# A change to a kernel

A Trainium2 kernel in raw Bass. Each change is traced through the code before it is run; then its result is given, and at the end why.

## The inputs

From the reference program:

~~~python
kernel_name = 'mk_prb_d2_jaxref_r8_3534d8'
~~~

The reference program's inputs, by name, type and shape:

~~~text
L0_attn_inputs: float32 [8, 1024, 128]
L0_attn_key_param_tokens: float32 [512, 128]
L0_attn_value_param_tokens: float32 [512, 128]
L0_ffn_norm_scale: float32 [128]
L0_ffn_wg: float32 [128, 16]
L0_ffn_bg: float32 [16]
L0_ffn_w1: float32 [16, 128, 256]
L0_ffn_b1: float32 [16, 256]
L0_ffn_w2: float32 [16, 128, 128]
L0_ffn_b2: float32 [16, 128]
L1_attn_Wq: float32 [128, 128]
L1_attn_Wk: float32 [128, 128]
L1_attn_Wv: float32 [128, 128]
L1_attn_Wb: float32 [128, 4]
L1_attn_conv_q_w: float32 [128, 1, 4]
L1_attn_conv_k_w: float32 [128, 1, 4]
L1_attn_conv_v_w: float32 [128, 1, 4]
L1_attn_rms_w: float32 [32]
L1_attn_Wo: float32 [128, 128]
L1_ffn_w_gate: float32 [352, 128]
L1_ffn_w_up: float32 [352, 128]
L1_ffn_w_down: float32 [128, 352]
~~~

## The kernel

This version passes the check below. Parts that the changes do not touch are left out, as marked.

~~~python
import math
from contextlib import ExitStack
import numpy as np
import concourse.bass as bass
from concourse import mybir
F32 = mybir.dt.float32
F32R = mybir.dt.float32r
BF16 = mybir.dt.bfloat16
I32 = mybir.dt.int32
ALU = mybir.AluOpType
ACT = mybir.ActivationFunctionType
AX = mybir.AxisListType.X
P = 128
BATCH, SEQ, DIM = 8, 1024, 128
TOKENS = BATCH * SEQ
TILE = 512
SUBS = TILE // P
TILES = TOKENS // TILE
NSUB = TOKENS // P
PARAMS = 512
PC = PARAMS // P
EXPERTS, TOPK = 16, 4
LIMIT, ALPHA = 7.0, 1.702
GLU_LIMIT = LIMIT / (1.0 + math.exp(-ALPHA * LIMIT))
EPS = 1e-5
HEADS, HD = 4, 32
TAPS = 4
CH = 32
FFN = 352
FP4 = 16
FCH = [(0, 128), (128, 128), (256, 96)]
GROUP = 128
GROUPS = SEQ // GROUP
NCH = BATCH * GROUP // CH
EXPONENT = 0x7F800000
FP4_MAGIC = 1.5 * 2.0 ** 23 * 0.5
FP4_SHIFT = 2.0 ** 22
FP4_ONE = 1.0 + 2.0 ** -19
class Chain:
    def __init__(self, eng, sem, base):
        self.eng, self.sem, self.base, self.n = eng, sem, base, 0
    def step(self, ins):
        self.n += 1
        ins.then_inc(self.sem, 1)
        self.eng.wait_ge(self.sem, self.base + self.n)
def wait_free(eng, sem, t, per_tile, depth=2):
    if isinstance(t, int) and t < depth:
        return
    eng.wait_ge(sem, (t - (depth - 1)) * per_tile)
def wait_landed(eng, sems, t, u, per_tile):
    eng.wait_ge(sems[u], (t // 2 + 1) * per_tile)
def wait_sent(eng, sems, t, u, per_tile):
    if isinstance(t, int) and t < 2:
        return
    eng.wait_ge(sems[u], (t // 2) * per_tile)
# ... lines 56 to 64 stand in the diff
                stage(s - lag, (s - lag) % 2)
    for s in range(first):
        straight(s)
    with eng.Fori(first // 2, tiles // 2) as i:
        for u in range(2):
            for lag, stage in stages:
                stage(2 * i + (u - lag), (u - lag) % 2)
    for s in range(tiles, tiles + most):
        straight(s)
FP4_STEPS = 8
def fp4(eng, chain, x, out, inv, scale, tmp, groups):
    blocks = "p (g k) -> p g k"
    spread = lambda a: a.unsqueeze(2).to_broadcast([a.shape[0], groups, FP4])
    v = lambda a: a.rearrange(blocks, k=FP4)
    chain.step(eng.tensor_reduce(scale, v(x), AX, ALU.max, apply_absolute_value=True))
    chain.step(eng.tensor_scalar(scale, scale, 1.0 / 6.0, 1e-12, ALU.mult, ALU.max))
    chain.step(eng.reciprocal(inv, scale))
    chain.step(eng.tensor_tensor(v(out), v(x), spread(inv), ALU.mult))
    chain.step(eng.tensor_scalar(tmp.bitcast(I32), out.bitcast(I32), EXPONENT, None, ALU.bitwise_and))
    chain.step(eng.tensor_scalar(tmp, tmp, 1.0, FP4_MAGIC, ALU.max, ALU.mult))
    chain.step(eng.tensor_tensor(out, out, tmp, ALU.add))
    chain.step(eng.tensor_tensor(out, out, tmp, ALU.subtract))
    return eng.tensor_tensor(v(out), v(out), spread(scale), ALU.mult)
FP4_SCALE_STEPS, FP4_ROUND_STEPS = 4, 2
def fp4_scale(eng, chain, x, out, inv, scale, groups):
    v = lambda a: a.rearrange("p (g k) -> p g k", k=FP4)
    chain.step(eng.tensor_reduce(scale, v(x), AX, ALU.max, apply_absolute_value=True))
    chain.step(eng.tensor_scalar(scale, scale, 1.0 / 6.0, 1e-12, ALU.mult, ALU.max))
    chain.step(eng.reciprocal(inv, scale))
    chain.step(eng.tensor_scalar(scale, scale, -1.0, None, ALU.mult))
    return eng.tensor_tensor(v(out), v(x), inv.unsqueeze(2).to_broadcast([inv.shape[0], groups, FP4]), ALU.mult)
def fp4_round(eng, chain, x, over, neg_scale, groups):
    v = x.rearrange("p (g k) -> p g k", k=FP4)
    chain.step(eng.scalar_tensor_tensor(x, over, FP4_SHIFT * FP4_ONE, x, ALU.add, ALU.add))
    chain.step(eng.scalar_tensor_tensor(x, over, FP4_SHIFT * FP4_ONE, x, ALU.add, ALU.subtract))
    return eng.tensor_tensor(v, v, neg_scale.unsqueeze(2).to_broadcast([neg_scale.shape[0], groups, FP4]), ALU.mult)
def broadcast_rows(ap, rows):
    return ap.rearrange("(a n) -> a n", a=1).to_broadcast([rows, ap.shape[0]])
def two_blocks_kernel(nc, x, key, value, norm_scale, wg, bg, w1, b1, w2, b2,
                      Wq, Wk, Wv, Wb, conv_q, conv_k, conv_v, rms_w, Wo, w_gate, w_up, w_down, out):
    with ExitStack() as ctx:
        def keep(name, shape, dt=F32):
            return ctx.enter_context(nc.sbuf_tensor(name, shape, dt))
        def scratch(name, shape, dt=F32):
            return nc.dram_tensor(name, shape, dt, kind="Internal").ap()
        w = dict(
# ... lines 111 to 115 left out
            gram_wg=keep("gram_wg", [P, DIM + EXPERTS]),
            bg=keep("bg_rows", [P, EXPERTS]),
            w1=keep("w1s", [P, EXPERTS, 2, DIM]),
            w2=keep("w2s", [P, EXPERTS, DIM]),
            b1=keep("b1s", [P, 2, EXPERTS]),
            b2=keep("b2s", [48, 3, DIM], BF16),
            sel=keep("sel", [48, EXPERTS, P], BF16),
# ... lines 123 to 142 left out
        with ExitStack() as front:
            def hold(name, shape, dt=F32):
                return front.enter_context(nc.sbuf_tensor(name, shape, dt))
            f = dict(
                xmT=hold("xmT", [P, TOKENS]),
                logits=hold("logits", [P, NSUB, EXPERTS]),
                top=hold("top", [P, NSUB, 8]),
# ... lines 150 to 159 left out
def setup_pass(nc, w, x, key, value, norm_scale, wg, bg, w1, b1, w2, b2,
               Wq, Wk, Wv, Wb, conv_q, conv_k, conv_v, rms_w, Wo, w_gate, w_up, w_down):
    with ExitStack() as ctx:
# ... lines 163 to 167 left out
        w1_raw = sb("w1_raw", [P, EXPERTS, 2 * DIM])
        b1_raw = sb("b1_raw", [EXPERTS, 2 * DIM])
# ... lines 170 to 172 left out
        wg_raw = sb("wg_raw", [P, EXPERTS])
# ... lines 174 to 191 left out
        chain_sem, turned, taken = sem("setup_chain"), sem("setup_turned"), sem("setup_taken")
# ... lines 193 to 202 left out
        def _(block):
# ... lines 204 to 219 left out
            def _(act):
                for i, m in enumerate((Wq, Wk, Wv)):
                    act.dma_start(qkv_raw[:, i, :], m).then_inc(act_loaded, 16)
                for i, m in enumerate((conv_q, conv_k, conv_v)):
# ... lines 224 to 231 left out
                for i, m in enumerate((w_gate, w_up)):
                    for c, (at, n) in enumerate(FCH):
# ... lines 234 to 239 left out
            def _(pool):
# ... lines 241 to 247 left out
                for r in range(3):
                    fill.step(pool.affine_select(out=w["sel"][:, :, :], in_=w["sel"][:, :, :], compare_op=ALU.not_equal,
                                       fill=1.0, base=-16 * r, pattern=[[-1, EXPERTS], [0, P]],
                                       channel_multiplier=1))
                for h in range(HEADS):
                    rows = slice(HD * h, HD * h + HD)
                    fill.step(pool.affine_select(out=w["upper"][rows, 0, :], in_=w["upper"][rows, 0, :],
                                       compare_op=ALU.is_gt, fill=0.0, base=0, pattern=[[1, CH]],
# ... lines 256 to 267 left out
            def _(dve):
# ... lines 269 to 275 left out
                chain.step(dve.tensor_scalar(diff[:, :], var[:, :], EPS, None, ALU.add))
                dve.tensor_copy(tmp[:, :], diff[:, :]).then_inc(to_root, 1)
                dve.wait_ge(rooted, 1)
                chain.step(dve.reciprocal(w["rs"][:, :], diff[:, :]))
                chain.step(dve.tensor_tensor(tmp[:, :], var[:, :], w["rs"][:, :], ALU.mult))
                chain.step(dve.tensor_tensor(tmp[:, :], tmp[:, :], w["rs"][:, :], ALU.mult))
                dve.tensor_scalar(tmp[:, :], tmp[:, :], EPS, None, ALU.add).then_inc(to_root, 1)
                dve.wait_ge(rooted, 2)
                chain.step(dve.reciprocal(var[:, :], diff[:, :]))
                chain.step(dve.tensor_tensor(w["rr"][:, :], var[:, :], w["rs"][:, :], ALU.mult))
                chain = Chain(dve, chain_sem, 0)
# ... lines 287 to 296 left out
                dve.tensor_copy(w["ident16"][:, :], w["ident"][:, :]).then_inc(chain_sem, 1)
                chain.n += 1
                for s in range(2):
                    dve.tensor_scalar(w["w1"][:, :, s, :], w1_split[:, :, s, :], scale_col[:, 0:1], None,
                                      ALU.mult).then_inc(chain_sem, 1)
                    chain.n += 1
                dve.tensor_scalar(w["gram_wg"][:, DIM:], wg_raw[:, :], scale_col[:, 0:1], None,
                                  ALU.mult).then_inc(chain_sem, 1)
                chain.n += 1
                chain.step(dve.tensor_copy(w["b2"][:, 0, :], b2_raw[:, :]))
                chain.step(dve.tensor_tensor(b2_rest[:, :], b2_raw[:, :], w["b2"][:, 0, :], ALU.subtract))
                chain.step(dve.tensor_copy(w["b2"][:, 1, :], b2_rest[:, :]))
                chain.step(dve.tensor_tensor(b2_rest[:, :], b2_rest[:, :], w["b2"][:, 1, :], ALU.subtract))
# ... lines 310 to 314 left out
                for c, (at, n) in enumerate(FCH):
# ... lines 316 to 321 left out
                dve.tensor_copy(w["b1"][:, 0, :], ps[2][:, 0:EXPERTS]).then_inc(taken, 1)
                dve.tensor_scalar(w["b1"][:, 1, :], ps[2][:, EXPERTS:2 * EXPERTS], 1.0, None,
                                  ALU.add).then_inc(taken, 1)
                dve.wait_ge(taken, 9)
            @block.tensor
            def _(pe):
# ... lines 328 to 330 left out
                for i in range(2):
                    for c, (at, n) in enumerate(FCH):
# ... lines 333 to 335 left out
                for c, (at, n) in enumerate(FCH):
# ... lines 337 to 347 left out
                for s in range(2):
                    mm = pe.transpose(ps[2][:, EXPERTS * s:EXPERTS * s + EXPERTS], b1_split[:, s, :],
                                      ident[0:EXPERTS, 0:EXPERTS])
# ... lines 351 to 356 left out
def variance(dve, chain, st, mean, var, diff, tmp):
    me, m2e, mo, m2o = (st[:, :, k] for k in (1, 2, 4, 5))
    chain.step(dve.tensor_tensor(mean[:, :], me, mo, ALU.add))
    chain.step(dve.tensor_scalar(mean[:, :], mean[:, :], 0.5, None, ALU.mult))
    chain.step(dve.tensor_tensor(diff[:, :], me, mo, ALU.subtract))
    chain.step(dve.scalar_tensor_tensor(out=diff[:, :], in0=diff[:, :], scalar=0.25, in1=diff[:, :], op0=ALU.mult,
                                        op1=ALU.mult))
    chain.step(dve.tensor_tensor(tmp[:, :], m2e, m2o, ALU.add))
    chain.step(dve.scalar_tensor_tensor(out=var[:, :], in0=tmp[:, :], scalar=1.0 / DIM, in1=diff[:, :],
                                        op0=ALU.mult, op1=ALU.add))
def turn_pass(nc, w, f):
    with ExitStack() as ctx:
# ... lines 369 to 376 left out
        lg = [sb(f"lg{i}", [P, SUBS, EXPERTS]) for i in range(2)]
        top = [sb(f"top8_{i}", [P, SUBS, 8]) for i in range(2)]
# ... lines 379 to 389 left out
        chain_sem, pre, acc_done, lg_done = sem("turn_chain"), sem("turn_pre"), sem("acc_done"), sem("lg_done")
# ... lines 391 to 394 left out
        def _(block):
            @block.vector
            def _(dve):
                dve.tensor_scalar(one_rs[:, :], w["rs"][:, :], 1.0, None, ALU.add).then_inc(pre, 1)
# ... lines 399 to 401 left out
                def centre(t, u):
# ... lines 403 to 405 left out
                    for j in range(SUBS):
                        col = SUBS * t + j
                        dve.tensor_scalar(xm[u][:, j, :], acc[:, bass.ds(col, 1), :].rearrange("p a d -> p (a d)"),
                                          w["mean"][:, bass.ds(col, 1)], w["rr"][:, bass.ds(col, 1)],
                                          ALU.subtract, ALU.mult).then_inc(xm_ready, 1)
                def norms(t, u):
                    chain = Chain(dve, chain_sem, t * CHAIN)
# ... lines 413 to 415 left out
                    z = zl[u][:, :, 0:2 * (DIM + EXPERTS)].rearrange("p a (b k) -> p a b k", b=2)
                    for a in range(2):
# ... lines 418 to 420 left out
                        dve.tensor_tensor(lg[u][:, 2 * a:2 * a + 2, :], z[:, a, :, DIM:],
                                          w["bg"][:, :].unsqueeze(1).to_broadcast([P, 2, EXPERTS]),
                                          ALU.add).then_inc(z_read, 1)
                    dve.wait_ge(z_read, 4 * (t + 1))
                    dve.tensor_reduce(l2[u][:, :], zx[u][:, :, :], AX, ALU.add).then_inc(l2_ready, 1)
                    for j in range(SUBS):
                        last = dve.max(top[u][:, j, :], lg[u][:, j, :])
                    chain.step(last)
                    dve.tensor_copy(f["logits"][:, bass.ds(SUBS * t, SUBS), :], lg[u][:, :, :]).then_inc(lg_done, 1)
                    chain.step(dve.tensor_copy(f["top"][:, bass.ds(SUBS * t, SUBS), :], top[u][:, :, :]))
                def scale(t, u):
                    chain = Chain(dve, scale_chain, t)
                    dve.wait_ge(rooted, t + 1)
                    chain.step(dve.reciprocal(inv[u][:, :], root[u][:, :]))
                    wait_free(dve, s_turned, t, 1)
                    dve.scalar_tensor_tensor(out=xs[u][:, :, :], in0=xm[u][:, :, :], scalar=float(PARAMS) ** 0.5,
                                             in1=inv[u][:, :].unsqueeze(2).to_broadcast([P, SUBS, DIM]),
                                             op0=ALU.mult, op1=ALU.mult).then_inc(xs_ready, 1)
                sweep(dve, TILES, [(0, centre), (1, norms), (1, scale)])
                dve.wait_ge(lg_done, TILES)
            @block.scalar
            def _(act):
# ... lines 443 to 463 left out
                sweep(act, TILES, [(2, keep_s), (0, keep_m), (0, static_copy), (1, take_root), (0, residual)])
                act.wait_ge(acc_done, NSUB)
                act.wait_ge(s_kept, TILES)
            @block.tensor
            def _(pe):
                def turn_m(t, u):
                    pe.wait_ge(xm_ready, (t + 1) * SUBS)
                    wait_free(pe, m_kept, t, 1)
                    wait_free(pe, m_static, t, 1)
                    for j in range(SUBS):
                        mm = pe.transpose(tr[u][:, P * j:P * j + P], xm[u][:, j, :], w["ident"][:, :])
                    mm.then_inc(m_turned, 1)
                def project_z(t, u):
                    pe.wait_ge(m_static, t + 1)
                    wait_free(pe, z_read, t, 4)
                    n = DIM + EXPERTS
                    for j in range(SUBS):
                        mm = pe.matmul(zl[u][:, j // 2, (j % 2) * n:(j % 2) * n + n], mT[u][:, P * j:P * j + P],
                                       w["gram_wg"][:, :], start=True, stop=True)
                    mm.then_inc(z_ready, 1)
                def turn_s(t, u):
                    pe.wait_ge(xs_ready, t + 1)
                    wait_free(pe, s_kept, t, 1)
                    for j in range(SUBS):
                        mm = pe.transpose(trs[u][:, P * j:P * j + P], xs[u][:, j, :], w["ident"][:, :])
                    mm.then_inc(s_turned, 1)
                sweep(pe, TILES, [(0, turn_m), (0, project_z), (1, turn_s)])
def tokens_pass(nc, w, f):
    with ExitStack() as ctx:
        def sb(name, shape, dt=F32):
            return ctx.enter_context(nc.sbuf_tensor(name, shape, dt))
        def sem(name):
            return ctx.enter_context(nc.semaphore(name))
        gel = [sb(f"gel{i}", [P, PC, TILE]) for i in range(2)]
        full = [P, NSUB, EXPERTS]
        above, ties, cum, cum2 = sb("above", full), sb("ties", full), sb("cum", full), sb("cum2", full)
        room = sb("room", [P, NSUB])
        parts = sb("parts", [P, NSUB, 48], BF16)
        part_tile = [sb(f"part_tile{i}", [P, SUBS, 48], BF16) for i in range(2)]
        ps_w = [ctx.enter_context(nc.psum_tensor(f"tok_w{i}", [P, TILE], F32)) for i in range(4)]
        ps_o = [ctx.enter_context(nc.psum_tensor(f"tok_o{i}", [P, SUBS, DIM], F32)) for i in range(2)]
        ps_g = [ctx.enter_context(nc.psum_tensor(f"tok_g{i}", [48, TILE], BF16)) for i in range(2)]
        scored, gelued, mixed, added = sem("scored"), sem("gelued"), sem("mixed"), sem("tok_added")
        chain_sem, exped, to_exp, parted = sem("gate_chain"), sem("gate_exped"), sem("gate_to_exp"), sem("parted")
        part_copied, g_turned, g_kept, passed = sem("part_copied"), sem("g_turned"), sem("g_kept"), sem("tok_passed")
        acc, logits, top = w["acc"], f["logits"], f["top"]
        @nc_block(nc)
        def _(block):
            @block.vector
            def _(dve):
# ... lines 514 to 546 stand in the diff
                       .then_inc(part_copied, 1)
                def keep_g(t, u):
                    dve.wait_ge(g_turned, t + 1)
                    dve.tensor_copy(f["gateT"][:, bass.ds(TILE * t, TILE)], ps_g[u][:, :]).then_inc(g_kept, 1)
                def add(t, u):
# ... lines 552 to 569 stand in the diff
                    for c in range(PC):
                        if not (isinstance(t, int) and t == 0):
                            pe.wait_ge(gelued, (t - 1) * PC + c + 1)
                        pe.matmul(ps_w[c][:, :], w["keyT"][:, P * c:P * c + P],
                                  f["xsT"][:, bass.ds(TILE * t, TILE)], start=True, stop=True).then_inc(scored, 1)
                def turn_gates(t, u):
                    wait_free(pe, g_kept, t, 1)
                    wait_before_product(pe, passed, part_copied, t + 1)
                    for j in range(SUBS):
                        mm = pe.transpose(ps_g[u][:, P * j:P * j + P], part_tile[u][:, j, :], w["ident16"][:, :])
                    mm.then_inc(g_turned, 1)
                def mix(t, u):
                    pe.wait_ge(gelued, (t + 1) * PC)
                    wait_free(pe, added, t, 1)
                    for j in range(SUBS):
                        for c in range(PC):
# ... lines 586 to 592 stand in the diff
            return ctx.enter_context(nc.sbuf_tensor(name, shape, dt))
        def sem(name):
            return ctx.enter_context(nc.semaphore(name))
        prod = [sb(f"prod{i}", [P, TILE]) for i in range(2)]
        b_raw = [sb(f"b_raw{i}", [P, TILE]) for i in range(2)]
        b_clip = [sb(f"b_clip{i}", [P, TILE]) for i in range(2)]
        glu_a = [sb(f"glu_a{i}", [P, TILE]) for i in range(2)]
        w1_hi = sb("w1_hi", [P, EXPERTS, 2, DIM], F32R)
        w1_lo = sb("w1_lo", [P, EXPERTS, 2, DIM], F32R)
        x_hi = [sb(f"x_hi{i}", [P, TILE], F32R) for i in range(2)]
        x_lo = [sb(f"x_lo{i}", [P, TILE], F32R) for i in range(2)]
        w1_hi_ready, w1_lo_ready = sem("w1_hi_ready"), sem("w1_lo_ready")
        x_hi_ready, x_lo_ready = sem("x_hi_ready"), sem("x_lo_ready")
        hid = [sb(f"hid{i}", [P, TILE]) for i in range(4)]
        gates = sb("gate_tile", [48, TILE], BF16)
        ps_a = [ctx.enter_context(nc.psum_tensor(f"moe_a{i}", [P, TILE], F32)) for i in range(2)]
        ps_b = [ctx.enter_context(nc.psum_tensor(f"moe_b{i}", [P, TILE], F32)) for i in range(2)]
        ps_g = [ctx.enter_context(nc.psum_tensor(f"moe_g{i}", [P, TILE], F32)) for i in range(2)]
        ps_y = ctx.enter_context(nc.psum_tensor("moe_y", [P, SUBS, DIM], F32))
        up_a, up_b, gate_up, passed = sem("up_a"), sem("up_b"), sem("gate_up"), sem("ex_passed")
        b_copied, b_cut, a_glu = sem("b_copied"), sem("b_cut"), sem("a_glu")
        multiplied, weighted, down, added = sem("multiplied"), sem("weighted"), sem("down"), sem("moe_added")
        gates_copied, biased, counted = sem("gates_copied"), sem("biased"), sem("moe_counted")
        acc = w["acc"]
        E = EXPERTS
        def before(t, e, k):
            if e >= k:
                return t, e - k
            return None if isinstance(t, int) and t == 0 else (t - 1, e - k + E)
        def tiles(step, tail, eng):
            def tile(t, u, more=True):
                for e in range(E):
                    step(t, u, e, more)
            tile(0, 0)
            tile(1, 1)
            with eng.Fori(1, TILES // 2 - 1) as i:
                for u in range(2):
                    tile(2 * i + u, u)
            tile(TILES - 2, 0)
            tile(TILES - 1, 1, False)
            tail()
        @nc_block(nc)
        def _(block):
            @block.tensor
            def _(pe):
                def up(t, parity, e):
# ... lines 639 to 646 left out
                    if isinstance(t, int) and t == 0:
# ... lines 648 to 660 left out
                def down_proj(t, e):
                    pe.wait_ge(weighted, t * E + e + 1)
                    if e == 0 and not (isinstance(t, int) and t == 0):
# ... lines 664 to 669 left out
                def bias(t):
                    pe.wait_ge(gates_copied, t + 1)
                    for j in range(SUBS):
                        for r in range(3):
                            mm = pe.matmul(ps_y[:, j, :], gates[:, P * j:P * j + P], w["b2"][:, r, :],
                                           start=False, stop=False, skip_group_check=True)
                    mm.then_inc(biased, 1)
                def step(t, parity, e, more):
                    up(t, parity, e)
                    if before(t, e, 3):
                        down_proj(*before(t, e, 3))
                    if before(t, e, 1):
                        gate(*before(t, e, 1))
                    if e == 8:
                        bias(t)
                def tail():
                    down_proj(TILES - 1, E - 3)
                    gate(TILES - 1, E - 1)
                    down_proj(TILES - 1, E - 2)
                    down_proj(TILES - 1, E - 1)
                tiles(step, tail, pe)
            @block.scalar
            def _(act):
                def split(e):
                    act.activation(w1_hi[:, e, :, :], w["w1"][:, e, :, :], ACT.Copy).then_inc(w1_hi_ready, 1)
                def split_tile(t, parity):
                    if not (isinstance(t, int) and t < 2):
# ... lines 697 to 699 left out
                def step(t, parity, e, more):
                    u = e % 2
                    n = t * E + e
                    if isinstance(t, int) and t == 0 and e + 2 < E:
                        split(e + 2)
                    if e == 9 and more:
                        split_tile(t + 1, 1 - parity)
                    act.wait_ge(up_a, n + 1)
                    if before(t, e, 2):
                        act.wait_ge(multiplied, n - 1)
                    act.activation(glu_a[u][:, :], ps_a[u][:, :], ACT.Gelu_apprx_sigmoid,
                                   bias=w["b1"][:, 0, e:e + 1]).then_inc(a_glu, 1)
                    act.wait_ge(up_b, n + 1)
                    if before(t, e, 2):
                        act.wait_ge(b_cut, n - 1)
                    act.activation(b_raw[u][:, :], ps_b[u][:, :], ACT.Identity, bias=w["b1"][:, 1, e:e + 1])\
                       .then_inc(b_copied, 1)
                    if e == 4:
                        if not (isinstance(t, int) and t == 0):
                            act.wait_ge(biased, t)
                        act.activation(gates[:, :], f["gateT"][:, bass.ds(TILE * t, TILE)], ACT.Copy)\
                           .then_inc(gates_copied, 1)
# ... lines 722 to 724 left out
                tiles(step, lambda: None, act)
            @block.vector
            def _(dve):
# ... lines 728 to 750 left out
                def add(t):
                    dve.wait_ge(down, (t + 1) * E)
                    row = acc[:, bass.ds(SUBS * t, SUBS), :]
                    dve.tensor_tensor(row, row, ps_y[:, :, :], ALU.add).then_inc(added, 1)
                def split(e):
                    dve.wait_ge(w1_hi_ready, e + 1)
                    dve.tensor_tensor(w1_lo[:, e, :, :], w["w1"][:, e, :, :], w1_hi[:, e, :, :], ALU.subtract)\
                       .then_inc(w1_lo_ready, 1)
                def split_tile(t, parity):
                    if not (isinstance(t, int) and t < 2):
                        dve.wait_ge(up_b, (t - 1) * E)
                    dve.wait_ge(x_hi_ready, t + 1)
                    dve.tensor_tensor(x_lo[parity][:, :], f["xmT"][:, bass.ds(TILE * t, TILE)], x_hi[parity][:, :],
                                      ALU.subtract).then_inc(x_lo_ready, 1)
# ... lines 765 to 770 left out
                def step(t, parity, e, more):
                    if isinstance(t, int) and t == 0 and e + 2 < E:
                        split(e + 2)
                    if e == 6 and not (isinstance(t, int) and t == 0):
                        count(t - 1)
                    if e == 11 and more:
                        split_tile(t + 1, 1 - parity)
                    if before(t, e, 1):
                        cut_b(*before(t, e, 1))
                    if before(t, e, 2):
                        weigh(*before(t, e, 2))
                    if before(t, e, 1):
                        multiply(*before(t, e, 1))
                    if e == 3 and not (isinstance(t, int) and t == 0):
                        add(t - 1)
                def tail():
                    cut_b(TILES - 1, E - 1)
                    weigh(TILES - 1, E - 2)
                    multiply(TILES - 1, E - 1)
                    weigh(TILES - 1, E - 1)
                    add(TILES - 1)
                    count(TILES - 1)
# ... lines 793 to 796 left out
                tiles(step, tail, dve)
def project_pass(nc, w, kept):
    with ExitStack() as ctx:
# ... lines 800 to 811 left out
        QG = TILE // FP4
# ... lines 813 to 826 left out
        chain_sem, to_root, rooted_all = sem("prj_chain"), sem("prj_to_root"), sem("prj_rooted")
# ... lines 828 to 837 left out
        def _(block):
# ... lines 839 to 843 left out
            def _(dve):
                chain = Chain(dve, chain_sem, 0)
                variance(dve, chain, w["st"], mean, var, diff, tmp)
                dve.tensor_scalar(tmp[:, :], var[:, :], EPS, None, ALU.add).then_inc(to_root, 1)
                dve.wait_ge(rooted_all, 1)
                chain.step(dve.reciprocal(rs[:, :], diff[:, :]))
# ... lines 850 to 852 left out
                spread = lambda a: a[:, :].unsqueeze(2).to_broadcast([P, QG, FP4])
                def quant_max(t, u):
                    dve.wait_ge(xn_ready, (t + 1) * SUBS)
                    if not (isinstance(t, int) and t == 0):
                        dve.wait_ge(xq_ready, t)
                    dve.tensor_reduce(q_scale[:, :], xn[u][:, :, :].rearrange(groups, k=FP4), AX, ALU.max,
# ... lines 859 to 863 left out
                def quant_invert(t, u):
                    dve.wait_ge(quant_chain, 4 * t + 2)
                    dve.reciprocal(q_inv[:, :], q_scale[:, :]).then_inc(quant_chain, 1)
                    dve.wait_ge(quant_chain, 4 * t + 3)
                    dve.tensor_scalar(q_scale[:, :], q_scale[:, :], -1.0, None, ALU.mult).then_inc(quant_chain, 1)
                def quant_divide(t, u):
                    dve.wait_ge(quant_chain, 4 * t + 3)
                    wait_free(dve, q_turned, t, 1)
                    dve.tensor_tensor(xq[u][:, :, :].rearrange(groups, k=FP4),
                                      xn[u][:, :, :].rearrange(groups, k=FP4), spread(q_inv), ALU.mult)\
                       .then_inc(xq_scaled, 1)
                def quant_add(t, u):
                    dve.wait_ge(q_over_ready, t + 1)
                    x = xq[u][:, :, :].rearrange(flat)
                    dve.scalar_tensor_tensor(x, q_over[:, :], FP4_SHIFT * FP4_ONE, x, ALU.add, ALU.add)\
                       .then_inc(round_chain, 1)
                def quant_subtract(t, u):
                    dve.wait_ge(round_chain, 2 * t + 1)
                    x = xq[u][:, :, :].rearrange(flat)
                    dve.scalar_tensor_tensor(x, q_over[:, :], FP4_SHIFT * FP4_ONE, x, ALU.add, ALU.subtract)\
                       .then_inc(round_chain, 1)
                def quant_multiply(t, u):
# ... lines 886 to 888 left out
                    dve.tensor_tensor(x, x, spread(q_scale), ALU.mult).then_inc(xq_ready, 1)
# ... lines 890 to 897 left out
                def heads_turn(t, u):
# ... lines 899 to 901 left out
                    if not (isinstance(t, int) and t == 0):
# ... lines 903 to 907 left out
                def heads_sum(k):
                    def stage(t, u):
                        dve.wait_ge(squared, 2 * t + k + 1)
                        dve.tensor_reduce(n2[:, NT * k:NT * k + NT], sq[k][:, :].rearrange("p (n d) -> p n d", d=HD),
                                          AX, ALU.add).then_inc(head_chain, 1)
                    return stage
                def heads_scale(t, u):
                    dve.wait_ge(head_chain, 6 * t + 2)
                    dve.tensor_scalar(n2[:, 0:NT], n2[:, 0:NT], float(HD), None, ALU.mult).then_inc(n2_ready, 1)
                def heads_invert(t, u):
                    dve.wait_ge(rooted, t + 1)
                    dve.reciprocal(inv[:, :], root[:, :]).then_inc(head_chain, 1)
# ... lines 920 to 933 left out
                sweep(dve, TILES, [(2, heads_turn), (0, quant_max), (2, heads_sum(0)),
# ... lines 935 to 938 left out
            def _(act):
# ... lines 940 to 952 left out
                def size(t, u):
                    act.wait_ge(xq_scaled, t + 1)
                    if not (isinstance(t, int) and t == 0):
# ... lines 956 to 976 left out
                def keep_past(t, u):
                    if u == 0:
                        act.wait_ge(nT_ready, t + 1)
                        if not (isinstance(t, int) and t == 0):
# ... lines 981 to 988 left out
                sweep(act, TILES, [(0, normalise), (2, square), (0, keep_n), (1, squash((0,))), (0, size), (1, squash((1,))), (1, squash((2, 3))), (2, norm), (0, keep_past), (0, keep_q)])
            @block.tensor
            def _(pe):
                def turn(t, u):
                    pe.wait_ge(xn_ready, (t + 1) * SUBS)
                    if not (isinstance(t, int) and t == 0):
# ... lines 995 to 998 left out
                def turn_q(t, u):
                    pe.wait_ge(xq_ready, t + 1)
                    if not (isinstance(t, int) and t == 0):
# ... lines 1002 to 1005 left out
                def convolve(t, u, which):
# ... lines 1007 to 1011 left out
                    for k in which:
                        if not (isinstance(t, int) and t == 0):
# ... lines 1014 to 1018 left out
                def betas(t, u):
                    if not (isinstance(t, int) and t == 0):
# ... lines 1021 to 1023 left out
                sweep(pe, TILES, [(1, lambda t, u: convolve(t, u, (0,))), (0, turn), (1, lambda t, u: convolve(t, u, (1, 2))), (1, betas), (0, turn_q)])
            @block.sync
            def _(sp):
# ... lines 1027 to 1035 left out
                sweep(sp, TILES, [(0, store_q), (2, store)])
                for u in range(2):
                    sp.wait_ge(q_stored[u], 16 * TILES // 2)
                    sp.wait_ge(stored[u], 48 * TILES // 2)
def delta_pass(nc, w, kept):
    with ExitStack() as ctx:
# ... lines 1042 to 1080 left out
        SOLVED = [2 * sum(len(pieces(i)) for i in range(j)) for j in range(CH)]
        SOLVE = SOLVED[CH - 1]
        def share_out(first):
            weight = [(1, 4, 1, 1)[k % 4] for k in range(2 * first, 4 * CG)]
# ... lines 1085 to 1098 left out
        def program(eng, step):
            for s in range(4):
                step(s, s % 2, True, s > 0)
            with eng.Fori(2, GROUPS // 2) as i:
# ... lines 1103 to 1106 left out
        def _(block):
            @block.sync
            def _(sp):
                def step(g, u, prepare, scan):
                    if prepare:
                        wide = "p (b c) t -> p b (c t)"
                        wait_free(sp, k_turned, g, 1)
                        sp.dma_start(k_in[u][:, :, :].rearrange(wide, c=CG), cols(kept["k"], g)).then_inc(loaded[u], 16)
                        wait_free(sp, read_s, g, STEPS)
                        for a in range(2):
                            sp.dma_start(kq_in[u][:, a, :, :].rearrange(wide, c=CG), cols(kept["kq"][:, a, :], g))\
                              .then_inc(loaded[u], 16)
                        wait_free(sp, rt_ready, g, STEPS)
                        sp.dma_start(v_in[u][:, :, :].rearrange(wide, c=CG), cols(kept["v"], g)).then_inc(loaded[u], 16)
# ... lines 1121 to 1133 left out
            def _(pe):
                def gram(g, u, quarters):
                    if quarters[0] == 0:
                        wait_landed(pe, loaded, g, u, 64)
                    for quarter in quarters:
                        if not (isinstance(g, int) and g == 0 and quarter < 2):
# ... lines 1140 to 1146 left out
                def scan(g, u, while_waiting):
                    for c in range(CG):
                        at = [g * STEPS + 2 * c + h for h in range(2)]
                        for h in range(2):
                            if isinstance(g, int) and g == 0 and c == 0:
# ... lines 1152 to 1181 left out
                def step(s, u, prepare, scan_too):
                    if not scan_too:
                        gram(s, u, range(4))
                        return
                    def while_waiting(place):
                        if prepare and place in GRAM_PLACES:
                            gram(s, u, GRAM_PLACES[place])
                    scan(s - 1, 1 - u, while_waiting)
                program(pe, step)
            @block.scalar
            def _(act):
                def step(s, u, prepare, scan_too):
                    g = s - 1
                    if prepare:
                        if not (isinstance(s, int) and s == 0):
                            act.wait_ge(t_ready, s)
                        act.activation(tinv[:, :, :], eye[:, :, :], ACT.Copy).then_inc(eyed, 1)
                    if scan_too:
                        wait_sent(act, o_stored, g, 1 - u, 16)
                        for c in range(CG):
                            at = [g * STEPS + 2 * c + h for h in range(2)]
                            for h in range(2):
                                act.wait_ge(mid_done, at[h] + 1)
                                if not (isinstance(g, int) and g == 0 and c == 0):
                                    act.wait_ge(out_done, at[h] - 1)
                                act.activation(mid[h][:, :, :], ps_m[h][:, :, :], ACT.Copy).then_inc(mid_ready, 1)
                            for h in range(2):
                                act.wait_ge(s_added, at[h] + 1)
                                chunks = o_buf[1 - u][:, :, :].rearrange("p (b c) t -> p b c t", c=CG)
                                act.activation(chunks[:, HB * h:HB * h + HB, c, :], ps_s[h][:, :, 32:64], ACT.Copy)\
                                   .then_inc(o_copied, 1)
                        act.wait_ge(o_copied, STEPS * s)
                        act.dma_start(cols(kept["o"], g),
                                      o_buf[1 - u][:, :, :].rearrange("p (b c) t -> p b (c t)", c=CG))\
                           .then_inc(o_stored[1 - u], 16)
# ... lines 1217 to 1219 left out
            def _(dve):
                def take_gram(s, u, quarters):
                    if quarters[0] == 0:
                        wait_free(dve, out_done, s, STEPS)
                        if not (isinstance(s, int) and s == 0):
                            dve.wait_ge(l_turned, s)
                    for quarter in quarters:
                        dve.wait_ge(grammed, 4 * s + quarter + 1)
                        part = slice(8 * quarter, 8 * quarter + 8)
                        for a, dst in ((0, lt[:, part, :]), (1, ak[u][:, 0, part, :])):
# ... lines 1230 to 1232 left out
                def turn_gram(s, u):
# ... lines 1234 to 1236 left out
                    if not (isinstance(s, int) and s == 0):
# ... lines 1238 to 1241 left out
                def eliminate(s, columns):
                    for j in columns:
                        m, parts, before = j + 1, pieces(j), SOLVE * s + SOLVED[j]
# ... lines 1245 to 1247 left out
                        for a, b in parts:
# ... lines 1249 to 1251 left out
                        for i, (a, b) in enumerate(parts):
                            dve.wait_ge(solve, before + i + 1)
                            dve.tensor_tensor(tinv[:, a:b, 0:m], tinv[:, a:b, 0:m], area(a, b), ALU.subtract)\
# ... lines 1255 to 1258 left out
                def residue(g, u, c, h):
                    at = g * STEPS + 2 * c + h
                    dve.wait_ge(read_s, at + 1)
                    if not (isinstance(g, int) and g == 0 and c == 0):
# ... lines 1263 to 1265 left out
                    dve.tensor_tensor(rT[h][:, :, :], v, ps_s[h][:, :, 0:32], ALU.subtract).then_inc(rt_ready, 1)
# ... lines 1267 to 1269 left out
                def update(g, c, h):
                    at = g * STEPS + 2 * c + h
                    dve.wait_ge(out_done, at + 1)
                    if isinstance(g, int) and g == 0 and c == 0:
# ... lines 1274 to 1276 left out
                    dve.tensor_tensor(S[h][:, :, :], S[h][:, :, :], ps_s[h][:, :, 64:96], ALU.add)\
# ... lines 1278 to 1281 left out
                def step(s, u, prepare, scan_too):
                    slots = 2 * CG
                    first = 1 if scan_too else 0
                    if prepare and not scan_too:
                        take_gram(s, u, range(4))
                        turn_gram(s, u)
                    todo = iter(share_out(first))
                    for i in range(slots):
                        for h in range(2):
                            if scan_too:
                                if i % 2 == 0:
                                    residue(s - 1, 1 - u, i // 2, h)
                                else:
                                    update(s - 1, i // 2, h)
                            if h == 1 and scan_too and prepare and i in GRAM_PLACES:
                                take_gram(s, u, GRAM_PLACES[i])
                                if i == first - 1:
                                    turn_gram(s, u)
                            if prepare and i >= first:
                                eliminate(s, next(todo))
                    if prepare:
                        dve.wait_ge(solve, SOLVE * (s + 1))
                    if prepare:
                        turn_t(s, u)
                program(dve, step)
def finish_pass(nc, w, kept, out):
    with ExitStack() as ctx:
# ... lines 1309 to 1347 left out
        def _(block):
# ... lines 1349 to 1352 left out
            def _(sp):
# ... lines 1354 to 1363 left out
                sweep(sp, TILES, [(0, load), (2, store)])
                for u in range(2):
                    sp.wait_ge(stored[u], 16 * TILES // 2)
            @block.tensor
            def _(pe):
                def up_proj(t, u, subtiles):
                    wait_landed(pe, x_loaded, t, u, 16)
                    for j in subtiles:
                        for a, read, done in ((0, silued, gate_up), (1, up_copied, up)):
                            if not (isinstance(t, int) and t == 0 and j < 2):
# ... lines 1374 to 1376 left out
                def turn_h(t, u):
                    pe.wait_ge(h_ready, 2 * (t + 1))
                    if not (isinstance(t, int) and t == 0):
                        pe.wait_ge(h_copied, 3 * t)
                    for c, (at, n) in enumerate(FCH):
# ... lines 1382 to 1385 left out
                def project(t, u):
                    pe.wait_ge(o_ready, t + 1)
                    pe.wait_ge(h_copied, 3 * (t + 1))
                    if not (isinstance(t, int) and t == 0):
                        pe.wait_ge(final, t)
                    for j in range(SUBS):
                        pe.matmul(ps_f[:, j, :], oN[u][:, P * j:P * j + P], w["wo"][:, :], start=True, stop=False)
                        for c, (at, n) in enumerate(FCH):
# ... lines 1394 to 1396 left out
                sweep(pe, TILES, [(2, turn_h), (0, lambda t, u: up_proj(t, u, (0, 1))), (2, project),
                                  (0, lambda t, u: up_proj(t, u, (2, 3)))])
            @block.scalar
            def _(act):
# ... lines 1401 to 1413 left out
                def copy_h(t, u):
                    for c, (at, n) in enumerate(FCH):
                        act.wait_ge(h_turned, 3 * t + c + 1)
                        if c == 0 and not (isinstance(t, int) and t == 0):
                            act.wait_ge(down, t)
                        act.activation(hT[c][0:n, :], ps_h[c][0:n, :], ACT.Copy).then_inc(h_copied, 1)
                def size_h(t, u):
                    for h in range(2):
                        act.wait_ge(h_scaled, 2 * t + h + 1)
                        if not (isinstance(t, int) and t == 0):
# ... lines 1424 to 1429 left out
                sweep(act, TILES, [(1, square_o), (2, copy_h), (1, root_o), (0, lambda t, u: silu(t, u, (0, 1))),
                                   (1, size_h), (0, lambda t, u: silu(t, u, (2, 3)))])
            @block.vector
            def _(dve):
                def turn_o(t, u):
                    wait_landed(dve, o_loaded, t, u, 16)
                    if not (isinstance(t, int) and t == 0):
                        dve.wait_ge(o_ready, t)
                    dve.transpose(rows[:, :], o_in[u][:, :]).then_inc(turned, 1)
                def sum_o(t, u):
                    dve.wait_ge(turned, t + 1)
                    dve.wait_ge(squared, t + 1)
                    dve.tensor_reduce(m2[:, :], sq[:, :].rearrange("p (n d) -> p n d", d=HD), AX, ALU.add)\
                       .then_inc(o_chain, 1)
                def mean_o(t, u):
                    dve.wait_ge(o_chain, 3 * t + 1)
                    dve.tensor_scalar(m2[:, :], m2[:, :], 1.0 / HD, EPS, ALU.mult, ALU.add).then_inc(m2_ready, 1)
                def invert_o(t, u):
                    dve.wait_ge(rooted, t + 1)
                    dve.reciprocal(inv[:, :], root[:, :]).then_inc(o_chain, 1)
# ... lines 1450 to 1465 left out
                spread = lambda a, h: a.rearrange("p (j g) -> p j g", j=SUBS)[:, 2 * h:2 * h + 2, :].unsqueeze(3)\
                                       .to_broadcast([P, 2, NB, FP4])
                def max_h(t, u):
                    dve.wait_ge(joined, t + 1)
                    if not (isinstance(t, int) and t == 0):
                        dve.wait_ge(h_ready, 2 * t)
                    dve.tensor_reduce(h_scale[:, :], flat(u).rearrange("p (g k) -> p g k", k=FP4), AX, ALU.max,
# ... lines 1473 to 1477 left out
                def invert_h(t, u):
                    dve.wait_ge(h_chain, 4 * t + 2)
                    dve.reciprocal(h_inv[:, :], h_scale[:, :]).then_inc(h_chain, 1)
# ... lines 1481 to 1483 left out
                def divide_h(h):
                    def stage(t, u):
                        dve.wait_ge(h_chain, 4 * t + 3)
                        x = half(hid[u], h).rearrange(groups, k=FP4)
                        dve.tensor_tensor(x, x, spread(h_inv[:, :], h), ALU.mult).then_inc(h_scaled, 1)
                    return stage
                def add_h(h):
                    def stage(t, u):
                        dve.wait_ge(h_over, 2 * t + h + 1)
                        x = half(hid[u], h)
                        dve.scalar_tensor_tensor(x, half(over, h), FP4_SHIFT * FP4_ONE, x, ALU.add, ALU.add)\
                           .then_inc(round_chain, 1)
                    return stage
                def subtract_h(h):
                    def stage(t, u):
                        dve.wait_ge(round_chain, 4 * t + 1 + h)
                        x = half(hid[u], h)
                        dve.scalar_tensor_tensor(x, half(over, h), FP4_SHIFT * FP4_ONE, x, ALU.add, ALU.subtract)\
                           .then_inc(round_chain, 1)
                    return stage
                def multiply_h(h):
                    def stage(t, u):
# ... lines 1506 to 1508 left out
                        dve.tensor_tensor(x, x, spread(h_scale[:, :], h), ALU.mult).then_inc(h_ready, 1)
                    return stage
                def finish(t, u):
                    dve.wait_ge(down, t + 1)
                    wait_sent(dve, stored, t, u, 16)
                    dve.tensor_tensor(result[u][:, :, :], acc[:, bass.ds(SUBS * t, SUBS), :], ps_f[:, :, :],
                                      ALU.add).then_inc(final, 1)
                sweep(dve, TILES, [(1, turn_o), (1, join), (1, sum_o), (1, max_h), (1, mean_o), (1, scale_h),
# ... lines 1517 to 1536 left out
~~~

## The check

Each version is built for the chip and then run in the instruction-level simulator with its race detector on. The run must end, and the outputs must be finite and agree with the reference within bounds. A version can fail by a data race, a semaphore race, a deadlock, NaN or inf, wrong values, a read of memory that it has not written, or a refusal by the build. The simulator fills memory that was never written with NaN and refuses most reads of bytes that still belong to an earlier tile.

## Change 1, to the kernel above

~~~diff
--- before.py
+++ after.py
@@ -56,9 +56,9 @@
 def wait_before_product(pe, passed, sem, value):
     pe.wait_ge(sem, value)
     pe.sem_inc(passed, 1)
-def sweep(eng, tiles, stages):
+def sweep(eng, tiles, stages, straight_steps=0):
     most = max(lag for lag, _ in stages)
-    first = most + 2 + (most % 2)
+    first = max(most + 2 + (most % 2), straight_steps)
     def straight(s):
         for lag, stage in stages:
             if 0 <= s - lag < tiles:
@@ -514,33 +514,42 @@
                 chain = Chain(dve, chain_sem, 0)
                 spread = lambda a: a.unsqueeze(2).to_broadcast(full)
                 fourth = spread(top[:, :, TOPK - 1])
-                chain.step(dve.tensor_tensor(above[:, :, :], logits[:, :, :], fourth, ALU.is_gt))
-                chain.step(dve.tensor_tensor(ties[:, :, :], logits[:, :, :], fourth, ALU.is_equal))
-                chain.step(dve.tensor_reduce(room[:, :], above[:, :, :], AX, ALU.add))
-                chain.step(dve.tensor_scalar(room[:, :], room[:, :], -1.0, float(TOPK), ALU.mult, ALU.add))
-                a, b = ties, cum
-                for k in range(4):
-                    d = 1 << k
-                    dve.tensor_tensor(b[:, :, d:], a[:, :, d:], a[:, :, 0:EXPERTS - d], ALU.add)\
-                       .then_inc(chain_sem, 1)
-                    chain.n += 1
-                    chain.step(dve.tensor_copy(b[:, :, 0:d], a[:, :, 0:d]))
-                    a, b = b, (cum2 if b is cum else cum)
-                chain.step(dve.tensor_tensor(b[:, :, :], a[:, :, :], spread(room[:, :]), ALU.is_le))
-                chain.step(dve.tensor_tensor(ties[:, :, :], ties[:, :, :], b[:, :, :], ALU.mult))
-                chain.step(dve.tensor_tensor(above[:, :, :], above[:, :, :], ties[:, :, :], ALU.add))
-                dve.tensor_tensor(cum[:, :, :], logits[:, :, :], spread(top[:, :, 0]), ALU.subtract)\
-                   .then_inc(to_exp, 1)
-                dve.wait_ge(exped, 1)
-                chain.step(dve.tensor_tensor(cum2[:, :, :], cum2[:, :, :], above[:, :, :], ALU.mult))
-                chain.step(dve.tensor_reduce(room[:, :], cum2[:, :, :], AX, ALU.add))
-                chain.step(dve.reciprocal(room[:, :], room[:, :]))
-                chain.step(dve.tensor_tensor(cum2[:, :, :], cum2[:, :, :], spread(room[:, :]), ALU.mult))
-                for r in range(3):
-                    part = parts[:, :, 16 * r:16 * r + 16]
-                    chain.step(dve.tensor_copy(part, cum2[:, :, :]))
-                    if r < 2:
-                        chain.step(dve.tensor_tensor(cum2[:, :, :], cum2[:, :, :], part, ALU.subtract))
+                def find_fourth():
+                    chain.step(dve.tensor_tensor(above[:, :, :], logits[:, :, :], fourth, ALU.is_gt))
+                    chain.step(dve.tensor_tensor(ties[:, :, :], logits[:, :, :], fourth, ALU.is_equal))
+                    chain.step(dve.tensor_reduce(room[:, :], above[:, :, :], AX, ALU.add))
+                    chain.step(dve.tensor_scalar(room[:, :], room[:, :], -1.0, float(TOPK), ALU.mult, ALU.add))
+                def count_ties():
+                    a, b = ties, cum
+                    for k in range(4):
+                        d = 1 << k
+                        dve.tensor_tensor(b[:, :, d:], a[:, :, d:], a[:, :, 0:EXPERTS - d], ALU.add)\
+                           .then_inc(chain_sem, 1)
+                        chain.n += 1
+                        chain.step(dve.tensor_copy(b[:, :, 0:d], a[:, :, 0:d]))
+                        a, b = b, (cum2 if b is cum else cum)
+                def choose():
+                    rank, ranked = cum2, cum
+                    chain.step(dve.tensor_tensor(ranked[:, :, :], rank[:, :, :], spread(room[:, :]), ALU.is_le))
+                    chain.step(dve.tensor_tensor(ties[:, :, :], ties[:, :, :], ranked[:, :, :], ALU.mult))
+                    chain.step(dve.tensor_tensor(above[:, :, :], above[:, :, :], ties[:, :, :], ALU.add))
+                    dve.tensor_tensor(cum[:, :, :], logits[:, :, :], spread(top[:, :, 0]), ALU.subtract)\
+                       .then_inc(to_exp, 1)
+                def share():
+                    dve.wait_ge(exped, 1)
+                    chain.step(dve.tensor_tensor(cum2[:, :, :], cum2[:, :, :], above[:, :, :], ALU.mult))
+                    chain.step(dve.tensor_reduce(room[:, :], cum2[:, :, :], AX, ALU.add))
+                    chain.step(dve.reciprocal(room[:, :], room[:, :]))
+                    chain.step(dve.tensor_tensor(cum2[:, :, :], cum2[:, :, :], spread(room[:, :]), ALU.mult))
+                    for r in range(3):
+                        part = parts[:, :, 16 * r:16 * r + 16]
+                        chain.step(dve.tensor_copy(part, cum2[:, :, :]))
+                        if r < 2:
+                            chain.step(dve.tensor_tensor(cum2[:, :, :], cum2[:, :, :], part, ALU.subtract))
+                def gates(t, u):
+                    for tile, piece in enumerate((find_fourth, count_ties, choose, share)):
+                        if isinstance(t, int) and t == tile:
+                            piece()
                 def part_copy(t, u):
                     wait_free(dve, g_turned, t, 1)
                     dve.tensor_copy(part_tile[u][:, :, :], parts[:, bass.ds(SUBS * t, SUBS), :])\
@@ -552,18 +561,20 @@
                     dve.wait_ge(mixed, t + 1)
                     row = acc[:, bass.ds(SUBS * t, SUBS), :]
                     dve.tensor_tensor(row, row, ps_o[u][:, :, :], ALU.add).then_inc(added, 1)
-                sweep(dve, TILES, [(0, part_copy), (1, keep_g), (2, add)])
+                sweep(dve, TILES, [(0, gates), (4, part_copy), (5, keep_g), (2, add)])
                 dve.wait_ge(added, TILES)
             @block.scalar
             def _(act):
-                act.wait_ge(to_exp, 1)
-                act.activation(cum2[:, :, :], cum[:, :, :], ACT.Exp).then_inc(exped, 1)
+                def exponential(t, u):
+                    if isinstance(t, int) and t == 3:
+                        act.wait_ge(to_exp, 1)
+                        act.activation(cum2[:, :, :], cum[:, :, :], ACT.Exp).then_inc(exped, 1)
                 def gelu(t, u):
                     wait_free(act, mixed, t, 1)
                     for c in range(PC):
                         act.wait_ge(scored, t * PC + c + 1)
                         act.activation(gel[u][:, c, :], ps_w[c][:, :], ACT.Gelu).then_inc(gelued, 1)
-                sweep(act, TILES, [(0, gelu)])
+                sweep(act, TILES, [(0, exponential), (0, gelu)], straight_steps=4)
             @block.tensor
             def _(pe):
                 def score(t, u):
@@ -586,7 +597,7 @@
                             mm = pe.matmul(ps_o[u][:, j, :], gel[u][:, c, P * j:P * j + P], w["value"][:, c, :],
                                            start=(c == 0), stop=(c == PC - 1))
                     mm.then_inc(mixed, 1)
-                sweep(pe, TILES, [(0, score), (1, turn_gates), (1, mix)])
+                sweep(pe, TILES, [(0, score), (5, turn_gates), (1, mix)])
 def experts_pass(nc, w, f):
     with ExitStack() as ctx:
         def sb(name, shape, dt=F32):
~~~

### Trace

1. Hunks in order.
 - `sweep` gains `straight_steps` and raises `first`.
 - The DVE gate code splits into `find_fourth`, `count_ties`, `choose`, `share`, run by `gates` at t = 0..3. It touches `above`, `ties`, `cum`, `cum2`, `room`, `parts` and semaphores `gate_chain`, `gate_to_exp`, `gate_exped`.
 - The DVE sweep becomes gates lag 0, `part_copy` lag 4, `keep_g` lag 5, `add` lag 2.
 - On ACT, `Exp` moves into `exponential` at t = 3, with `straight_steps=4`.
 - On PE, `turn_gates` moves from lag 1 to lag 5. This concerns `part_tile`, `ps_g`, `part_copied`, `g_turned`, `g_kept`.

2. Loop bounds. `TILES` = 8192/512 = 16.
 - DVE and PE: most = 5, first = 5+2+1 = 8, `Fori(4, 8)` covers s = 8..15, and the tail is s = 16..20.
 - ACT: most = 0, first = max(2, 4) = 4, `Fori(2, 8)` covers s = 4..15, no tail.
 - Other sweeps keep the default 0 and their old `first`.
 - `first` is even everywhere, so no step is skipped or doubled.
 - At s = 8, lag 5 gives t = 3 with (0-5)%2 = 1, the right parity; lag 4 gives t = 4 with 0; lag 2 gives t = 6 with 0.

3. Are the four pieces each emitted once? `isinstance(t, int) and t == tile` is true only in the straight steps s = 0..3. Inside `Fori` t comes from the loop variable, so nothing is emitted. In the tail `0 <= s - lag < tiles` fails for lag 0. `exponential` needs t = 3 straight, and ACT's straight part is 0..3. Once each.

4. Buffer names in `choose`, by running `count_ties`.
 - k=0 writes cum from ties; then a=cum, b=cum2.
 - k=1 writes cum2 from cum; then a=cum2, b=cum.
 - k=2 writes cum; then a=cum, b=cum2.
 - k=3 writes cum2; then a=cum2, b=cum.

 The old code went on with a=cum2, b=cum, and `rank, ranked = cum2, cum` says the same. `chain` is one closed-over object, so `n` continues across pieces with base 0. The unstepped `tensor_tensor` of each k is covered by the next `chain.step`, which waits for both increments.

5. Hazards around Exp. ACT overwrites `cum2` after `act.wait_ge(to_exp, 1)`. DVE's last earlier read of `cum2` is the `is_le`, which was stepped before the to_exp instruction issued. `cum` is written by the to_exp instruction itself. `share` begins with `dve.wait_ge(exped, 1)`, then reads `cum2` and a stepped `above`. Between the two pieces DVE runs only `add(0)`, on `acc` and `ps_o[0]`. No overlap. `parts` ends with a stepped copy in s = 3, and `part_copy(0)` reads it at s = 4, so it is written first.

6. Does the first stretch deadlock?
 - ACT runs gelu(0), gelu(1), gelu(2) (`mixed` ≥ 1), then waits to_exp ≥ 1.
 - PE runs score(0); score(1), mix(0); score(2), mix(1); score(3), mix(2), where mix(2) needs `added` ≥ 1.
 - DVE at s = 2 issues `choose` ahead of `add(0)`, so to_exp depends on nothing outside DVE. Exp then runs, and `add(0)` needs only mixed ≥ 1, from mix(0), which needs gelu(0).
 - DVE s = 3: `share` waits exped, and ACT posts it before gelu(3). Then add(1) needs mixed ≥ 2.
 - PE s = 4: score(4) needs gelued 13..16 from gelu(3); gelu(3) needs mixed ≥ 2 from PE s = 2. mix(3) needs added ≥ 2.

 No cycle appears up to here.

7. First gate turn.
 - PE s = 5: turn_gates(0) waits part_copied ≥ 1, which DVE posts first in s = 4. mix(4) waits added ≥ 3, from add(2) in DVE s = 4, which needs mixed ≥ 3 from PE s = 3.
 - DVE s = 5: part_copy(1), then keep_g(0) waits g_turned ≥ 1 from PE s = 5, issued before mix(4). add(3) then needs mixed ≥ 4 from PE s = 4.

 General s: turn_gates(s-5) wants part_copied ≥ s-4 (DVE s-1) and g_kept ≥ s-6 (DVE s-2); mix(s-1) wants added ≥ s-2 (DVE s-1); part_copy(s-4) wants g_turned ≥ s-5 (PE s-1); keep_g(s-5) wants g_turned ≥ s-4 (PE s, before mix). Every edge goes to an earlier step, or to an earlier place in PE's same step.

 The tail: PE 16 runs score none, turn_gates(11), mix(15); PE 20 runs turn_gates(15), needing part_copied 16 from DVE 19; DVE 20 runs keep_g(15). It ends.

8. Slot reuse. `part_copy(t)` waits g_turned ≥ t-1, so tile t-2 is transposed before its `part_tile[u]` is overwritten. `turn_gates(t)` waits g_kept ≥ t-1, so `ps_g[u]` was read. Can a PSUM collision arise if the two 1 KiB `ps_g` tensors share a bank? Turn and keep moved by the same four steps, along with part_copy, so their relative order is what it was: turn_gates(t+1) against keep_g(t). Whether the allocator pads to a bank is not printed, but no new pairing arises.

9. End of the pass. `dve.wait_ge(added, TILES)` used to follow keep_g(15) at s = 16 and add(15) at s = 17. Now add(15) is at s = 17 and keep_g(13..15) at s = 18..20, so the wait no longer covers them. PE's turn_gates(15) waits g_kept ≥ 14, which covers keep_g(13). keep_g(14) and keep_g(15) have no wait before the block ends. Is that a race on `gateT`?

10. One reader is ACT in `experts_pass`, copying tile t into `gates` at e = 4; PE's `gate` reads `gateT` as well. For tiles 14 and 15 it runs after `act.wait_ge(b_cut, n - 1)`, met by DVE instructions far later on that queue. The Trainium skill describes VectorE's queue as strict FIFO, but warns that the pipeline drain is not a data fence for the next operation. Here many intervening DVE operations with awaited increments, from the many experts of tiles 0..13, separate them, so the near-neighbour hazard does not apply. The old keep_g(15) also had no wait on its own semaphore: it relied on a later DVE increment, or on the block end.

11. Other bytes of the last keep_g: `ps_g` in PSUM may be reallocated to the expert tensors, and the number of `g_kept` may be reused. Both rest on what `nc_block` does at its end (left out), and on whether a released semaphore is cleared. This is the one new exposure; the printed lines do not show a failure from it.

12. Values and legality: the arithmetic is unchanged, gate results still enter `gateT` before experts, and Gelu and Exp order only changes table loads. No new allocation or operand kind appears.

13. Weighing: order, parity, buffer names and waits all close. The riskiest access is the final `keep_g`, now outside `dve.wait_ge(added, TILES)`; for ACT's copy of `gateT` it is closed by the later `b_cut` wait in ACT, while its PSUM and semaphore reuse depend on the unseen block end. A pass is the likelier outcome, with a race at the pass boundary as the main alternative.

Verdict before the run: it passes the check (chance of passing: 66 in 100).

### Result

The version passed the check.

## Why change 1 passed

A near version deadlocked:

~~~text
DeadlockException: Deadlock detected!
simulate(): machine quiescent with 49 timeline(s) still parked — deadlock:
  core 0 I-1119: parked on SemWait { wait: SyncWait { sync_type: semaphore, id: 143, ant_name: Some("gate_exped"), wait_mode: sem_ge_imm, wait_value: Some(1), wait_reg: None }, receive_overhead_ns: 7 }
  core 0 I-14076: parked on SemWait { wait: SyncWait { sync_type: semaphore, id: 140, ant_name: Some("mixed"), wait_mode: sem_ge_reg, wait_value: None, wait_reg: Some("Activation_tmp_1280") }, receive_overhead_ns: 4 }
[cut]
~~~

From that version to this one:

~~~diff
--- before.py
+++ after.py
@@ -57,7 +57,7 @@
     pe.wait_ge(sem, value)
     pe.sem_inc(passed, 1)
-def sweep(eng, tiles, stages):
+def sweep(eng, tiles, stages, straight_steps=0):
     most = max(lag for lag, _ in stages)
-    first = most + 2 + (most % 2)
+    first = max(most + 2 + (most % 2), straight_steps)
     def straight(s):
         for lag, stage in stages:
@@ -575,5 +575,5 @@
                         act.wait_ge(scored, t * PC + c + 1)
                         act.activation(gel[u][:, c, :], ps_w[c][:, :], ACT.Gelu).then_inc(gelued, 1)
-                sweep(act, TILES, [(0, exponential), (0, gelu)])
+                sweep(act, TILES, [(0, exponential), (0, gelu)], straight_steps=4)
             @block.tensor
             def _(pe):
~~~

The place that could most easily have broken is `exponential` on the scalar queue. It emits the `Exp` only when `isinstance(t, int) and t == 3`, so step 3 must be a straight step. The ACT sweep has only lag 0, so `most` is 0 and the old formula gives `first` = 2: t = 0 and 1 are plain ints, and t = 2..15 come from `Fori(1, 8)`, where t is a loop expression. With `straight_steps=4`, `first` = max(2, 4) = 4, so t = 3 is an int and the `Exp` with `.then_inc(exped, 1)` is emitted once.

The near version lacks exactly that. No instruction there increments `gate_exped`, and its message shows a wait on `gate_exped` for 1: `dve.wait_ge(exped, 1)` in `share`. DVE stops before its later `add` stages, so `added` stalls, then `mix`. ACT's `gelu` parks on `mixed` through a register value (`Activation_tmp_1280`), which fits `wait_free` inside the loop.

The deciding rule comes from the code: a stage guarded by an int t exists only in the straight steps. DVE and PE have `most` = 5 and `first` = 8, so `gates` at t = 0..3 was safe without the new argument. A wait for an increment that is never issued would hang a chip too (not run).

The trace in hindsight. Steps 2 and 3 decided it: `first` = 4 on ACT, and "`exponential` needs t = 3 straight, and ACT's straight part is 0..3". Recounting gives `Fori(2, 8)` for ACT, `Fori(4, 8)` for DVE and PE, tails to s = 20; the edges of steps 6 and 7 hold. 

Steps 8, 9 and 11 lean on left-out lines (`nc_block`, PSUM placement). The pass settles for the checker that the last `keep_g`, outside the wait on `added`, raises no race; it settles nothing about the chip. Step 13 named that `keep_g` as riskiest, whereas the near version broke at the `Exp`.

To carry over. When a one-time stage guarded by `isinstance(t, int)` is put in a partly rolled sweep, compute each engine's own count of straight steps from its own lags and check that the guarded step falls inside it, above all where another engine waits on its increment.
